# A change to a kernel

A Trainium2 kernel in raw Bass. Each change is traced through the code before it is run; then its result is given, and at the end why.

## The inputs

From the reference program:

~~~python
kernel_name = 'mk_decoder_postln_d1_seqx_r8_6ca796'
~~~

The reference program's inputs, by name, type and shape:

~~~text
x: float32 [32, 128, 128]
ctx_1024: float32 [32, 128, 128]
mask_BxS2_bf0: bool [32, 128]
L0_attn_wq: float32 [128, 128]
L0_attn_wk: float32 [128, 128]
L0_attn_wv: float32 [128, 128]
L0_attn_wo: float32 [128, 128]
L0_xattn_Wq: float32 [128, 128]
L0_xattn_bq: float32 [128]
L0_xattn_Wk: float32 [128, 128]
L0_xattn_bk: float32 [128]
L0_xattn_Wv: float32 [128, 128]
L0_xattn_bv: float32 [128]
L0_ffn_Wr: float32 [8, 128]
L0_ffn_br: float32 [8]
L0_ffn_W1: float32 [8, 512, 128]
L0_ffn_b1: float32 [8, 512]
L0_ffn_W2: float32 [8, 128, 512]
L0_ffn_b2: float32 [8, 128]
L0_ffn_gamma: float32 [128]
L0_ffn_beta: float32 [128]
~~~

## The kernel

This version passes the check below. Parts that the changes do not touch are left out, as marked.

~~~python
from contextlib import ExitStack
import concourse.bass as bass
from concourse import mybir
def decoder_layer(nc, x, ctx_1024, mask, wq, wk, wv, wo, Wq, bq, Wk, bk, Wv, bv,
                  Wr, br, W1, b1, W2, b2, gamma, beta, out):
    F32, BF16, F16 = mybir.dt.float32, mybir.dt.bfloat16, mybir.dt.float16
    U8, U32, I32 = mybir.dt.uint8, mybir.dt.uint32, mybir.dt.int32
    ALU, ACT, AX = mybir.AluOpType, mybir.ActivationFunctionType, mybir.AxisListType
    B, P, D = x.shape
    H, HD = 16, D // 16
    E, F = W1.shape[0], W1.shape[1]
    FC = F // P
    TB = 4
    T = B // TB
    NT = TB * P
    HS = 64
    HR = P // HS
    HG = H // HR
    X_SCALE = 8.0
    HP = 10
    NEG = -1e30
    ROUND = 1.5 * 2.0 ** 23
    A_STEPS, B_STEPS, C_STEPS = 84, 80, 96
    CREDIT = 16
    ctx = ExitStack()
    with ctx:
        def sb(name, shape, dt=F32):
            return ctx.enter_context(nc.sbuf_tensor(name, shape, dt))
        counters = []
        def sem(name):
            s = ctx.enter_context(nc.semaphore(name))
            counters.append(s)
            return s
        def after(eng, s, n):
            eng.wait_ge(s, n + CREDIT)
        def after_dma(eng, s, n):
            eng.wait_ge(s, 16 * (n + CREDIT))
        class Chain:
            def __init__(self, eng, s):
                self.eng, self.s, self.n, self.turn = eng, s, 0, 0
            def __call__(self, instruction):
                instruction.then_inc(self.s, 1)
                self.n += 1
            def settle(self):
                self.eng.wait_ge(self.s, self.n + self.turn)
        X = sb("X", [P, B, D])
        Y = sb("Y", [P, B, D])
# ... lines 48 to 55 left out
        W_T = sb("W_T", [P, 3, D])
# ... lines 57 to 75 left out
        b2_parts = sb("b2_parts", [3 * E, 3, D], BF16)
        ident = sb("ident", [P, P])
        ident16 = sb("ident16", [P, P], BF16)
        ones = sb("ones", [P, P])
# ... lines 80 to 88 left out
        PS = ctx.enter_context(nc.psum_tensor("PS", [P, 8, 512], F32))
        x_sq = ctx.enter_context(nc.semaphore("x_sq"))
        x_ms = ctx.enter_context(nc.semaphore("x_ms"))
        x_rms = ctx.enter_context(nc.semaphore("x_rms"))
        x_scaled = ctx.enter_context(nc.semaphore("x_scaled"))
        w1_in = ctx.enter_context(nc.semaphore("w1_in"))
        w_int_ready = ctx.enter_context(nc.semaphore("w_int_ready"))
        w_ready = ctx.enter_context(nc.semaphore("w_ready"))
        w_scaled = ctx.enter_context(nc.semaphore("w_scaled"))
        w_top_ready = ctx.enter_context(nc.semaphore("w_top_ready"))
        small_psum = ctx.enter_context(nc.semaphore("small_psum"))
        small_ready = ctx.enter_context(nc.semaphore("small_ready"))
        wT_psum = ctx.enter_context(nc.semaphore("wT_psum"))
        w_high = ctx.enter_context(nc.semaphore("w_high"))
        x0_in = ctx.enter_context(nc.semaphore("x0_in"))
        x_in = ctx.enter_context(nc.semaphore("x_in"))
        w_in = ctx.enter_context(nc.semaphore("w_in"))
        xw_in = ctx.enter_context(nc.semaphore("xw_in"))
        ffn_in = ctx.enter_context(nc.semaphore("ffn_in"))
        out_done = ctx.enter_context(nc.semaphore("out_done"))
        consts = ctx.enter_context(nc.semaphore("consts"))
        prep_pe = ctx.enter_context(nc.semaphore("prep_pe"))
        prep_dve = ctx.enter_context(nc.semaphore("prep_dve"))
        prep_act = ctx.enter_context(nc.semaphore("prep_act"))
        prep_pool = ctx.enter_context(nc.semaphore("prep_pool"))
        w_abs_ready = ctx.enter_context(nc.semaphore("w_abs_ready"))
        w_split = ctx.enter_context(nc.semaphore("w_split"))
        b1_psum = ctx.enter_context(nc.semaphore("b1_psum"))
        dve_chain = ctx.enter_context(nc.semaphore("dve_chain"))
        act_chain = ctx.enter_context(nc.semaphore("act_chain"))
        pool_chain = ctx.enter_context(nc.semaphore("pool_chain"))
        ssq1 = sb("ssq1", [P, B])
        amax1 = sb("amax1", [P, B])
        rms1 = sb("rms1", [P, B])
        clip1 = sb("clip1", [P, B])
        rec1 = sb("rec1", [P, B])
        s1 = sb("s1", [P, B])
        inv1 = sb("inv1", [P, B])
        inv1sq = sb("inv1sq", [P, B])
        w_qk = sb("w_qk", [P, 1])
        c_qk = sb("c_qk", [P, B])
        c_v = sb("c_v", [P, B])
        xq_f = sb("xq_f", [P, TB, D])
        xq = sb("xq", [P, TB, D], BF16)
        xqT = sb("xqT", [P, TB, P], BF16)
        qkv = sb("qkv", [P, 4, 3 * D])
        QK = sb("QK", [P, 4, 2, H, HS], BF16)
        QKT = sb("QKT", [P, 8, HG, P], BF16)
        prod1 = QK[:].rearrange("p a b c d -> p (a b c d)").bitcast(F32).rearrange("p (a b) -> p a b", a=2)
        prod2 = QKT[:].rearrange("p a b c -> p (a b c)").bitcast(F32).rearrange("p (a b) -> p a b", a=2)
        S1 = sb("S1", [P, H * H])
        S1m = sb("S1m", [P, 2, H])
        S1d = sb("S1d", [P, 2, H * H])
        E1 = sb("E1", [P, 2, H * H])
        E1sum = sb("E1sum", [P, 2, H])
        E1inv = sb("E1inv", [P, 4, H])
        hctx = sb("hctx", [P, 2, D])
        ysq = sb("ysq", [P, TB, D])
        ssq2 = sb("ssq2", [P, TB])
        ms2 = sb("ms2", [P, TB])
        amax2 = sb("amax2", [P, TB])
        rms2 = sb("rms2", [P, TB])
        clip2 = sb("clip2", [P, TB])
        rec2 = sb("rec2", [P, TB])
        s2 = sb("s2", [P, TB])
        f2 = sb("f2", [P, TB])
        yq_f = sb("yq_f", [P, TB, D])
        yq = sb("yq", [P, TB, D], BF16)
        yqT = sb("yqT", [P, TB, P], BF16)
        z1 = sb("z1", [P, TB, D])
        bn1 = sb("bn1", [P, TB, 6])
        mv1 = sb("mv1", [P, TB, 2])
        ve1 = sb("ve1", [P, TB])
        rstd1 = sb("rstd1", [P, TB])
        shuffle = nc.dram_tensor("shuffle", [B, H, P, HD], F32, kind="Internal").ap()
        xq_ready = sem("xq_ready")
        xqT_psum = sem("xqT_psum")
        xqT_ready = sem("xqT_ready")
        qkv_psum = sem("qkv_psum")
        qkv_ready = sem("qkv_ready")
        qk_prod = sem("qk_prod")
        s1_ready = sem("s1_ready")
        e1_ready = sem("e1_ready")
        av_prod = sem("av_prod")
        qk_share = sem("qk_share")
        av_share = sem("av_share")
        s_psum = sem("s_psum")
        hctx_psum = sem("hctx_psum")
        hctx_ready = sem("hctx_ready")
        shuffled = sem("shuffled")
        y_in = sem("y_in")
        ysq_ready = sem("ysq_ready")
        ms2_ready = sem("ms2_ready")
        rms2_ready = sem("rms2_ready")
        yq_ready = sem("yq_ready")
        yqT_psum = sem("yqT_psum")
        yqT_ready = sem("yqT_ready")
        wo_psum = sem("wo_psum")
        z1_ready = sem("z1_ready")
        ve1_ready = sem("ve1_ready")
        rstd1_ready = sem("rstd1_ready")
        x1_ready = sem("x1_ready")
        x1s = sb("x1s", [P, TB, D])
# ... lines 192 to 197 left out
        HO = 8 * (HD + 1)
        VF = 8 * (HO + HD + 1)
# ... lines 200 to 206 left out
        PT = W1_raw[:].rearrange("p (a h) q -> p a h q", a=2)
# ... lines 208 to 298 left out
        stored = sem("stored")
        def bc(ap, n):
            return ap.unsqueeze(2).broadcast_to((ap.shape[0], ap.shape[1], n))
        def batch(t, i):
            return bass.ds(TB * t + i, 1)
        def tile(t):
            return bass.ds(TB * t, TB)
# ... lines 306 to 321 left out
        def slots(j, side, first, end, by=1):
            return QK[:, j, side, :, 0:6 * HD].rearrange("p h (s d) -> p h s d", d=HD)[:, :, first:end:by, :]
        def heads(ap):
            return ap.rearrange("p (h d) -> p h d", h=H)
        def banks(a):
            return PS[:, 2 * a:2 * a + 2, :]
        def half_heads(ap, a):
            pat = "p (g r) q -> p r g q" if len(ap.shape) == 3 else "p (g r) -> p r g"
            return ap[:, 8 * a:8 * a + 8].rearrange(pat, r=HR)
        def qk_products(eng, i, first, end):
            n = end - first
            q = qkv[:, i, 0:D].rearrange("p (d h a) -> p d h a", a=1, d=HD)[:, :, first:end, :]
            k = qkv[:, i, D:2 * D].rearrange("p (d a t) -> p d a t", a=1, t=H)
            return eng.tensor_tensor(prod1[:, i % 2, :].rearrange("p (d h t) -> p d h t", d=HD, h=H)[:, :, first:end, :],
                                     q.broadcast_to((P, HD, n, H)), k.broadcast_to((P, HD, n, H)), ALU.mult)
        def av_products(eng, i, first, end):
            n = end - first
            a = E1[:, i % 2, H * first:H * end].rearrange("p (h t a) -> p t h a", a=1, t=H)
            v = qkv[:, i, 2 * D:].rearrange("p (t a d) -> p t a d", a=1, t=H)
            return eng.tensor_tensor(prod2[:, i % 2, :].rearrange("p (t h d) -> p t h d", t=H, h=H)[:, :, first:end, :],
                                     a.broadcast_to((P, H, n, HD)), v.broadcast_to((P, H, n, HD)), ALU.mult)
        expert_slots = {(0, 3): ((), (0,)), (1, 0): ((1,), (2,)), (1, 1): ((3,), (4,)), (1, 2): ((5,), (6,)),
                        (1, 3): ((7,), ())}
        W_BANKS = (5, 4)
        def experts_at(u, j, end):
            return expert_slots.get((u, j), ((), ()))[end] if isinstance(u, int) else ()
        def diagonal(b):
            return v_frame[:, b].rearrange("p a (n c) -> p a n c", n=8)[:, :, :, 0:HD + 1]
        NC = E * FC
        def prepared(g):
            return (1, g + 2) if g + 2 < E else (0, g + 2 - E)
        block = ctx.enter_context(nc.Block())
        def bcast_dma(eng, dst, src, s):
            eng.dma_start(dst, src.rearrange("(a n) -> a n", a=1).broadcast_to((P, src.shape[0]))).then_inc(s, 16)
# ... lines 356 to 399 left out
        def _(pool):
# ... lines 401 to 421 left out
            ch.settle()
            pool.tensor_tensor(sel[:], bc(diag[:, 0, :], P), sel[:], ALU.mult).then_inc(consts, 1)
            pool.memset(xa[:, :, D - 1], 1.0).then_inc(consts, 1)
            pool.wait_ge(x_ms, 1)
            pool.tensor_tensor(rms1[:, 0:TB], ssq1[:, 0:TB], half[:, 0:TB], ALU.pow).then_inc(x_rms, 1)
            def a_turn(u, parity, there):
                first = isinstance(u, int) and u == 0
                for j in range(TB):
                    k = TB * u + j
                    l, i = divmod(j - 1, TB)
                    if there(-l):
                        after(pool, qkv_ready, k)
                        after(pool, s1_ready, k - 2)
                        qk_products(pool, i, 0, HP).then_inc(qk_prod, 1)
                    l, i = divmod(j - 2, TB)
                    if there(-l):
                        after(pool, e1_ready, k - 1)
                        after(pool, hctx_ready, k - 3)
                        av_products(pool, i, 0, HP).then_inc(av_prod, 1)
                    if first and j == 2:
                        pool.wait_ge(x_ms, 2)
# ... lines 443 to 466 left out
            def b_turn(u, parity, there):
# ... lines 468 to 471 left out
                for j in range(TB):
                    k = TB * u + j
                    if there(0):
                        after(pool, split_ready, k)
                        after(pool, high_ready, k + 1)
                        for side in range(2):
                            ch(pool.tensor_tensor(heads(qk_rest[:, side]), heads(qk_f[:, j % 2, side]),
                                                  slots(j, side, 4, 5)[:, :, 0, :], ALU.subtract))
                        ch.settle()
                        pool.tensor_tensor(QK[:, j, 1, :, 6 * HD], ones[:, 0:H],
# ... lines 482 to 487 left out
                        for side, low in enumerate((5, 2)):
                            last = pool.tensor_tensor(slots(j, side, low, low + 1)[:, :, 0, :], heads(qk_rest[:, side]),
                                                      slots(j, side, 1, 2)[:, :, 0, :], ALU.subtract)
                            if side == 0:
                                ch(last)
# ... lines 493 to 497 left out
            def c_turn(u, parity, there):
                for n in range(NC):
                    if n % FC == 2:
                        split_tile, e = prepared(n // FC)
                        if there(split_tile):
# ... lines 503 to 508 left out
                            pool.tensor_tensor(x_lo[:, e % 4, :], xe[:, e % 2, :], x_hi[:, e % 4, :],
                                               ALU.subtract).then_inc(xsplit_ready, 1)
                    if n == 7 and there(2):
                        after(pool, ve3_ready, u - 1)
# ... lines 513 to 519 left out
        def _(pe):
            pe.wait_ge(consts, 7)
            pe.wait_ge(prep_dve, 1)
            pe.matmul(PS[:, 0, 0:4], ones[:], w_abs[:], start=True, stop=True).then_inc(prep_pe, 1)
            pe.transpose(PS[:, 1, 0:B], mask_f[:], ident[0:B, 0:B]).then_inc(prep_pe, 1)
            pe.wait_ge(w_int_ready, 1)
            for n in range(4):
# ... lines 527 to 529 left out
            def expert(g):
                if g >= 1:
                    pe.wait_ge(w_split, g)
                for n in range(4):
                    pe.transpose(PS[:, W_BANKS[0], n * P:(n + 1) * P], W1_raw[:, 4 * g + n, :], ident[:])
                    last = pe.transpose(PS[:, W_BANKS[1], n * P:(n + 1) * P],
                                        W2_raw[:, g, n * P:(n + 1) * P], ident[:])
                last.then_inc(wT_psum, 1)
            def a_turn(u, parity, there):
                for j in range(TB):
# ... lines 540 to 543 left out
                    if there(-l):
                        after(pe, av_prod, k - 2)
                        after(pe, av_share, k - 2)
                        after(pe, hctx_ready, k - 3)
                        for t in range(H):
                            last = pe.matmul(PS[:, 6, 0:D], ident[:], prod2[:, i % 2, D * t:D * (t + 1)],
                                             start=(t == 0), stop=(t == H - 1))
                        last.then_inc(hctx_psum, 1)
                    if j == 0 and there(0):
                        after(pe, xq_ready, u + 1)
                        after(pe, xqT_ready, u)
                        for i in range(TB):
                            last = pe.transpose(PS[:, 0, i * 64:i * 64 + 64].bitcast(BF16), xq[:, i, :], ident16[:])
                        last.then_inc(xqT_psum, 1)
                        after(pe, xqT_ready, u + 1)
                    if there(0):
                        after(pe, qkv_ready, k - 1)
                        pe.matmul(PS[:, 1 + j % 2, 0:3 * D], xqT[:, j, :],
                                  w_intT[:, 0:3, :].rearrange("p a d -> p (a d)"),
                                  start=True, stop=True).then_inc(qkv_psum, 1)
                    if j == 0 and there(2):
                        after(pe, yq_ready, u - 1)
                        after(pe, yqT_ready, u - 2)
                        for i in range(TB):
                            last = pe.transpose(PS[:, 3, i * 64:i * 64 + 64].bitcast(BF16), yq[:, i, :], ident16[:])
                        last.then_inc(yqT_psum, 1)
                    if j == 1 and there(2):
                        after(pe, yqT_ready, u - 1)
                        after(pe, z1_ready, u - 2)
                        for i in range(TB):
                            last = pe.matmul(PS[:, 4, i * D:(i + 1) * D], yqT[:, i, :], w_intT[:, 3, :],
                                             start=True, stop=True)
                        last.then_inc(wo_psum, 1)
                    l, i = divmod(j - 1, TB)
                    if there(-l) and i % 2 == 0:
                        after(pe, qk_prod, k)
                        after(pe, qk_share, k)
                        after(pe, s1_ready, k - 2)
                        for d in range(HD):
                            last = pe.matmul(PS[:, 7, 0:H * H], ident[:], prod1[:, 0, H * H * d:H * H * (d + 1)],
                                             start=(d == 0), stop=(d == HD - 1))
                        last.then_inc(s_psum, 1)
                    if isinstance(u, int) and u == 0:
                        if j == 0:
                            pe.wait_ge(w1_in, 16 * 4)
                            pe.transpose(PS[:, 3, 0:E * FC], b1_rows[:], ident[0:E * FC, 0:E * FC]).then_inc(b1_psum, 1)
                        if j == 2:
                            pe.wait_ge(w_ready, 1)
                            pe.transpose(PS[:, 3, 64:64 + E], Wr_raw[:], ident[0:E, 0:E])
                            pe.wait_ge(xw_in, 16 * 8)
                            for n in range(3):
                                last = pe.transpose(PS[:, 3, (n + 1) * D:(n + 2) * D], W_raw[:, n, :], ident[:])
                            last.then_inc(small_psum, 1)
                            pe.wait_ge(ffn_in, 16 * 4)
                    for g in experts_at(u, j, 1):
                        expert(g)
            turns(pe, 2, a_turn)
            after(pe, z1_ready, T)
            after(pe, qkv_ready, B)
            def b_turn(u, parity, there):
                if there(0):
                    after(pe, x1s_ready, u + 1)
                    after(pe, qT_ready, TB * u - 1)
                    for i in range(TB):
                        last = pe.transpose(PS[:, 4, i * P:(i + 1) * P], x1s[:, i, :], ident[:])
                    last.then_inc(x1T_psum, 1)
                    after_dma(pe, ctx_in, u + 1)
                    after(pe, kT_ready, TB * u - 1)
                    for i in range(TB):
                        last = pe.transpose(PS[:, 5, i * P:(i + 1) * P], cs[:, i, :], ident[:])
                    last.then_inc(cT_psum, 1)
                def spread(bank, j, side, ready):
                    for g in range(HG):
                        last = pe.transpose(PS[:, bank, g * 64:(g + 1) * 64].bitcast(BF16),
                                            QK[:, j, side, HR * g:HR * g + HR, :].rearrange("p h r -> p (h r)"),
                                            ident16[:])
                    last.then_inc(ready, 1)
                def half_scores(a, left, right, used, ready):
                    for g in range(HG // 2):
                        for r in range(HR):
                            rows = slice(HS * r, HS * r + used)
                            last = pe.matmul(PS[:, 2 * a + r, g * P:(g + 1) * P], left[rows, HG // 2 * a + g, :],
                                             right[rows, HG // 2 * a + g, :], start=True, stop=True)
                    last.then_inc(ready, 1)
                for j in range(TB):
# ... lines 629 to 645 left out
                    if there(-((j - 6) // TB)):
                        after(pe, outT_ready, k - 5)
                        for a in range(2):
                            last = pe.transpose(PS[:, 7, a * HO:(a + 1) * HO], outT[:, a * P:(a + 1) * P],
                                                ident[0:HO, 0:HO])
                        last.then_inc(out_psum, 1)
                    l, i = divmod(j - 3, TB)
                    if there(-l):
                        after(pe, m_ready, k - 2)
                        after(pe, qT_ready, k - 1 if there(-((j - 2) // TB)) else B)
                        after(pe, qmT_ready, k - 3)
                        spread(4, i, 0, qmT_psum)
# ... lines 658 to 662 left out
                    def half_outputs(a):
                        l, i = divmod(j - 5, TB)
                        if there(-l):
                            after(pe, p_ready, 2 * (k - 5) + a + 1)
                            after(pe, att_ready, k - 5)
                            after(pe, v_ready, k - 4)
                            for n in range(8):
                                last = pe.matmul(PS[0:HO, 7, a * P:(a + 1) * P], v_frame[:, i % 2, a, HO * n:HO * (n + 1)],
                                                 PT[:, i % 2, 8 * a + n, :], start=(n == 0), stop=(n == 7))
                            if a == 1:
                                last.then_inc(pv_psum, 1)
                    def half_shifted(a):
                        l, i = divmod(j - 4, TB)
                        if there(-l):
                            after(pe, qmT_ready, k - 3)
                            after(pe, max_done, 2 * (k - 2) + a + 1 if there(-((j - 2) // TB)) else 2 * B)
                            after(pe, p_ready, 2 * (k - 5) + a + 1)
                            half_scores(a, KT[:, i], QmT[:, i % 2], 6 * HD + 4, scoreT_psum)
# ... lines 681 to 690 left out
            def c_turn(u, parity, there):
                def down(n, lag):
                    i = NC * (u - lag) + n
                    after(pe, h_lo_ready, i + 1)
                    o = PS[:, 4 + (parity - lag) % 2, :]
                    pe.matmul(o, W2_hi[:, n, :], h_hi[:, n % 4, :], start=False, stop=False)
                    pe.matmul(o, W2_hi[:, n, :], h_lo[:, n % 4, :], start=False, stop=False)
                    pe.matmul(o, W2_lo[:, n, :], h_hi[:, n % 4, :], start=False,
                              stop=(n == NC - 1)).then_inc(down_done, 1)
                for n in range(NC):
# ... lines 701 to 729 left out
                    if n == 4 and there(2):
                        after(pe, oT_ready, u - 1)
                        after(pe, rwT_ready, u if there(1) else T)
                        for i in range(TB):
                            last = pe.transpose(PS[:, 7, i * D:(i + 1) * D], oT[:, i * P:(i + 1) * P], ident[:])
                        last.then_inc(y3_psum, 1)
                    if n == 8 and there(0):
# ... lines 737 to 739 left out
                        for i in range(TB):
                            last = pe.transpose(PS[:, 7, i * P:(i + 1) * P], xa[:, i, :], ident[:])
                        last.then_inc(xaT_psum, 1)
                    if n == 11 and there(0):
# ... lines 744 to 756 left out
        def _(act):
            def x_squares(first, end):
                for b in range(first, end):
                    last = act.activation(Y[:, b, :], X[:, b, :], ACT.Square, accum_out=ssq1[:, b:b + 1])
                last.then_inc(x_sq, 1)
# ... lines 762 to 769 left out
            def high_weights(g):
                act.wait_ge(wT_psum, g + 1)
                for n, hi in enumerate((W1_hi, W2_hi)):
                    last = act.activation(hi[:, FC * g:FC * g + FC, :].rearrange("p a d -> p (a d)"),
                                          PS[:, W_BANKS[n], :], ACT.Copy, scale=w_scale[:, n:n + 1])
                last.then_inc(w_high, 1)
            def a_turn(u, parity, there):
                for j in range(TB):
                    k = TB * u + j
                    l, i = divmod(j - 2, TB)
                    if there(-l):
                        after(act, s1_ready, k - 1)
                        after(act, av_prod, k - 3)
                        act.activation(E1[:, i % 2, :], S1d[:, i % 2, :], ACT.Exp,
                                       scale=c_qk[:, batch(u + l, i)]).then_inc(e1_ready, 1)
                    for g in experts_at(u, j, 0):
# ... lines 786 to 790 left out
                    if there(0):
                        after(act, qkv_psum, k + 1)
                        after(act, av_prod, k - 3)
                        after(act, s1_ready, k - 2)
                        act.copy(qkv[:, j, :], PS[:, 1 + j % 2, 0:3 * D]).then_inc(qkv_ready, 1)
                    if isinstance(u, int) and u == 0 and j == 1:
                        act.wait_ge(x_in, 16)
                        x_squares(TB, B)
                    if isinstance(u, int) and u == 0 and j == 3:
                        act.wait_ge(small_psum, 1)
                        act.copy(Wr_T[:], PS[:, 3, 64:64 + E])
                        act.copy(W_T[:].rearrange("p a d -> p (a d)"), PS[:, 3, D:4 * D]).then_inc(small_ready, 1)
                        act.wait_ge(w_scaled, 1)
                    for g in experts_at(u, j, 1):
                        high_weights(g)
                    if j == 3 and there(1):
                        after_dma(act, y_in, TB * u)
                        after(act, ms2_ready, u - 1)
                        for i in range(TB):
                            last = act.activation(ysq[:, i, :], Y[:, batch(u - 1, i), :], ACT.Square,
                                                  accum_out=ssq2[:, i:i + 1])
                        last.then_inc(ysq_ready, 1)
                    if j == 0 and there(2):
                        after(act, yqT_psum, u - 1)
                        after(act, wo_psum, u - 2)
                        act.copy(yqT[:].rearrange("p a d -> p (a d)"), PS[:, 3, 0:256].bitcast(BF16)).then_inc(yqT_ready, 1)
            turns(act, 2, a_turn)
            after(act, frames_clear, 1)
            def b_turn(u, parity, there):
                if there(0):
                    after(act, x1T_psum, u + 1)
                    after(act, proj_psum, TB * u)
                    act.copy(x1T[:].rearrange("p a d -> p (a d)"), PS[:, 4, :]).then_inc(x1T_ready, 1)
                    after(act, cT_psum, u + 1)
                    act.copy(cT[:].rearrange("p a d -> p (a d)"), PS[:, 5, :]).then_inc(cT_ready, 1)
                for j in range(TB):
                    k = TB * u + j
                    if there(-((j - 6) // TB)):
                        after(act, pv_psum, k - 5)
                        act.copy(outT, PS[0:HO, 7, 0:2 * P]).then_inc(outT_ready, 1)
                    if there(0):
# ... lines 832 to 841 left out
                    def half_exp(a):
                        l, i = divmod(j - 4, TB)
                        if there(-l):
                            after(act, scoreT_psum, 2 * (k - 4) + a + 1)
                            act.activation(half_heads(PT[:, i % 2], a), banks(a).rearrange("p r (g q) -> p r g q", q=P),
                                           ACT.Exp, scale=HD ** -0.5).then_inc(p_ready, 1)
# ... lines 848 to 885 left out
        def _(dve):
            ch = Chain(dve, dve_chain)
            step, settle = ch, ch.settle
            def settle_apart():
                settle()
                dve.memset(spare[:], 0.0)
            dve.wait_ge(w_in, 16 * 5)
            step(dve.tensor_copy(mask_f[:], mask8[:]))
            settle()
            dve.tensor_reduce(w_abs[:], w_raw[:], AX.X, ALU.add, apply_absolute_value=True).then_inc(prep_dve, 1)
            dve.wait_ge(x0_in, 16)
            step(dve.tensor_reduce(amax1[:, 0:TB], X[:, 0:TB, :], AX.X, ALU.max, apply_absolute_value=True))
            dve.wait_ge(x_sq, 1)
            dve.tensor_scalar(ssq1[:, 0:TB], ssq1[:, 0:TB], 1.0 / D, 1e-6, ALU.mult, ALU.add).then_inc(x_ms, 1)
            dve.wait_ge(prep_pe, 2)
            step(dve.tensor_scalar(w_mean[:], PS[:, 0, 0:4], 1.0 / (D * D), 1e-5, ALU.mult, ALU.max))
            step(dve.tensor_scalar(mask_neg[:], PS[:, 1, 0:B], NEG, None, ALU.mult))
            settle()
            step(dve.reciprocal(w_inv[:], w_mean[:]))
            settle()
            step(dve.tensor_tensor(w_t[:], w_raw[:], bc(w_inv[:], D), ALU.mult))
            settle()
            step(dve.tensor_scalar(w_t[:], w_t[:], ROUND, -ROUND, ALU.add, ALU.add))
            settle()
            dve.tensor_scalar(w_int[:], w_t[:], 1.0, -1.0, ALU.min, ALU.max).then_inc(w_int_ready, 1)
            step(dve.tensor_tensor(w_qk[:], w_mean[:, 0:1], w_mean[:, 1:2], ALU.mult))
            def x_scales(first, end):
                b = slice(first, end)
                step(dve.tensor_tensor(clip1[:, b], amax1[:, b], rms1[:, b], ALU.mult))
                settle()
                step(dve.tensor_scalar(clip1[:, b], clip1[:, b], 1e-5, None, ALU.max))
                settle()
                step(dve.reciprocal(rec1[:, b], clip1[:, b]))
# ... lines 919 to 927 left out
            def center_weights():
                dve.wait_ge(w1_in, 16 * 4)
                step(dve.tensor_tensor(W1_raw[:, :, 0:D - 1], W1_raw[:, :, 0:D - 1],
                                       W1_raw[:, :, D - 1:D].broadcast_to((P, E * FC, D - 1)), ALU.subtract))
                step(dve.tensor_scalar(Wr_raw[:, 0:D - 1], Wr_raw[:, 0:D - 1], Wr_raw[:, D - 1:D], None, ALU.subtract))
                settle()
                step(dve.tensor_copy(Wr_raw[:, D - 1:D], br_col[:]))
                dve.wait_ge(b1_psum, 1)
                dve.tensor_copy(W1_raw[:, :, D - 1], PS[:, 3, 0:E * FC]).then_inc(w_ready, 1)
            def largest_weights():
                dve.wait_ge(w_ready, 1)
                dve.wait_ge(ffn_in, 16 * 4)
                step(dve.tensor_reduce(w_top_abs[:, 0:1], W1_raw[:].rearrange("p a d -> p (a d)"), AX.X, ALU.max,
                                       apply_absolute_value=True))
                step(dve.tensor_reduce(w_top_abs[:, 1:2], W2_raw[:].rearrange("p a d -> p (a d)"), AX.X, ALU.max,
                                       apply_absolute_value=True))
                settle()
                dve.tensor_scalar(w_top_abs[:], w_top_abs[:], 1e-12, None, ALU.max).then_inc(w_abs_ready, 1)
            def weight_scales():
                dve.wait_ge(w_top_ready, 1)
# ... lines 948 to 950 left out
                for n, target in enumerate((4, 9)):
                    step(dve.tensor_scalar(scale_bits[:, n:n + 1], top_bits[:, n:n + 1], -1.0,
                                           float((254 + target) << 23), ALU.mult, ALU.add))
                settle()
                dve.tensor_scalar(b2_scale[:], w_scale[:, 0:1], w_scale[:, 1:2], X_SCALE, ALU.mult, ALU.mult
# ... lines 956 to 961 left out
                settle()
                step(dve.tensor_tensor(b2_rest[:, 0, :], b2_rep[:], b2_parts[:, 0, :], ALU.subtract))
                settle()
                step(dve.tensor_copy(b2_parts[:, 1, :], b2_rest[:, 0, :]))
                settle()
                step(dve.tensor_tensor(b2_rest[:, 1, :], b2_rest[:, 0, :], b2_parts[:, 1, :], ALU.subtract))
                settle()
                step(dve.tensor_copy(b2_parts[:, 2, :], b2_rest[:, 1, :]))
            def low_weights(g):
                dve.wait_ge(w_high, g + 1)
                for n, (hi, lo) in enumerate(((W1_hi, W1_lo), (W2_hi, W2_lo))):
                    last = dve.scalar_tensor_tensor(lo[:, FC * g:FC * g + FC, :].rearrange("p a d -> p (a d)"),
                                                    PS[:, W_BANKS[n], :], w_scale[:, n:n + 1],
                                                    hi[:, FC * g:FC * g + FC, :].rearrange("p a d -> p (a d)"),
                                                    ALU.mult, ALU.subtract)
                    if n == 0:
                        step(last)
                last.then_inc(w_split, 1)
            def norm_stats(z, bn, mv, ve, ready):
                for i in range(TB):
                    step(dve.bn_stats(bn[:, i, :], z[:, i, :]))
                settle_apart()
                for i in range(TB):
                    step(dve.bn_aggr(mv[:, i, :], bn[:, i, :]))
                settle()
                dve.tensor_scalar(ve[:], mv[:, :, 1], 1e-5, None, ALU.add).then_inc(ready, 1)
            def norm_apply(o, z, mv, rstd):
                for i in range(TB):
                    last = dve.tensor_scalar(o(i), z[:, i, :], mv[:, i, 0:1], rstd[:, i:i + 1], ALU.subtract, ALU.mult)
                    if i < TB - 1:
                        step(last)
                return last
            def a_turn(u, parity, there):
                first = isinstance(u, int) and u == 0
                for j in range(TB):
                    k = TB * u + j
                    l2, i2 = divmod(j - 2, TB)
                    if there(-l2):
                        after(dve, e1_ready, k - 3)
                        if i2 % 2 == 0:
                            after(dve, s_psum, 2 * u + j // 2)
                            s = PS[:, 7, 0:H * H]
                        else:
                            after(dve, qk_prod, k - 1)
                            s = S1[:]
                            step(dve.tensor_reduce(s, prod1[:, 1, :].rearrange("p (d a) -> p a d", d=HD),
                                                   AX.X, ALU.add))
                            settle()
                        s = s.rearrange("p (h t) -> p h t", h=H)
                        step(dve.tensor_reduce(S1m[:, i2 % 2, :], s, AX.X, ALU.max))
                        settle()
                        dve.tensor_tensor(S1d[:, i2 % 2, :].rearrange("p (h t) -> p h t", h=H), s,
                                          bc(S1m[:, i2 % 2, :], H), ALU.subtract).then_inc(s1_ready, 1)
                    if j == 0 and there(0):
                        after(dve, xqT_psum, u)
                        for i in range(TB):
                            step(dve.tensor_scalar(xq_f[:, i, :], X[:, batch(u, i), :], rms1[:, batch(u, i)],
                                                   s1[:, batch(u, i)], ALU.mult, ALU.mult))
                        settle()
                        dve.tensor_scalar(xq[:], xq_f[:], ROUND, -ROUND, ALU.add, ALU.add).then_inc(xq_ready, 1)
                    l1, i1 = divmod(j - 1, TB)
                    if there(-l1):
                        after(dve, qkv_ready, k)
                        qk_products(dve, i1, HP, H).then_inc(qk_share, 1)
                    if there(-l2):
                        after(dve, e1_ready, k - 1)
                        av_products(dve, i2, HP, H).then_inc(av_share, 1)
                        step(dve.tensor_reduce(E1sum[:, i2 % 2, :], E1[:, i2 % 2, :].rearrange("p (h t) -> p h t", h=H),
                                               AX.X, ALU.add))
                        settle()
                        step(dve.reciprocal(E1inv[:, i2, :], E1sum[:, i2 % 2, :]))
                    for g in experts_at(u, j, 0):
                        low_weights(g)
                    l3, i3 = divmod(j - 3, TB)
                    if there(-l3):
                        after(dve, hctx_psum, k - 2)
                        after_dma(dve, shuffled, k - 4)
                        dve.scalar_tensor_tensor(hctx[:, i3 % 2, :].rearrange("p (h d) -> p h d", h=H),
                                                 PS[:, 6, 0:D].rearrange("p (h d) -> p h d", h=H),
                                                 c_v[:, batch(u + l3, i3)], bc(E1inv[:, i3, :], HD),
                                                 ALU.mult, ALU.mult).then_inc(hctx_ready, 1)
                    if first and j == 1:
                        center_weights()
                        largest_weights()
                    if first and j == 2:
                        dve.wait_ge(x_in, 16)
                        step(dve.tensor_reduce(amax1[:, TB:B], X[:, TB:B, :], AX.X, ALU.max, apply_absolute_value=True))
                        dve.wait_ge(x_sq, 2)
                        dve.tensor_scalar(ssq1[:, TB:B], ssq1[:, TB:B], 1.0 / D, 1e-6, ALU.mult, ALU.add).then_inc(x_ms, 1)
                    if first and j == 3:
                        dve.wait_ge(x_rms, 2)
                        x_scales(TB, B)
                        weight_scales()
                    for g in experts_at(u, j, 1):
                        low_weights(g)
                    if j == 3 and there(1):
                        after_dma(dve, y_in, TB * u)
                        step(dve.tensor_reduce(amax2[:], Y[:, tile(u - 1), :], AX.X, ALU.max, apply_absolute_value=True))
                        after(dve, ysq_ready, u)
                        dve.tensor_scalar(ms2[:], ssq2[:], 1.0 / D, 1e-6, ALU.mult, ALU.add).then_inc(ms2_ready, 1)
                    if j == 0 and there(2):
                        after(dve, rms2_ready, u - 1)
                        after(dve, yqT_psum, u - 2)
                        step(dve.tensor_tensor(clip2[:], amax2[:], rms2[:], ALU.mult))
                        settle()
                        step(dve.tensor_scalar(clip2[:], clip2[:], 1e-5, None, ALU.max))
                        settle()
                        step(dve.reciprocal(rec2[:], clip2[:]))
                        step(dve.tensor_scalar(f2[:], clip2[:], 1.0 / 127, w_mean[:, 3:4], ALU.mult, ALU.mult))
                        settle()
                        step(dve.tensor_scalar(s2[:], rec2[:], 127.0, None, ALU.mult))
                        settle()
                        for i in range(TB):
                            step(dve.tensor_scalar(yq_f[:, i, :], Y[:, batch(u - 2, i), :], rms2[:, i:i + 1],
                                                   s2[:, i:i + 1], ALU.mult, ALU.mult))
                        settle()
                        dve.tensor_scalar(yq[:], yq_f[:], ROUND, -ROUND, ALU.add, ALU.add).then_inc(yq_ready, 1)
                    if j == 2 and there(2):
                        after(dve, wo_psum, u - 1)
                        for i in range(TB):
                            last = dve.scalar_tensor_tensor(z1[:, i, :], PS[:, 4, i * D:(i + 1) * D], f2[:, i:i + 1],
                                                            X[:, batch(u - 2, i), :], ALU.mult, ALU.add)
                            if i < TB - 1:
                                step(last)
# ... lines 1086 to 1088 left out
                    if j == 3 and there(2):
                        after(dve, rstd1_ready, u - 1)
                        norm_apply(lambda i: X[:, batch(u - 2, i), :], z1, mv1, rstd1).then_inc(x1_ready, 1)
            turns(dve, 2, a_turn, ch, A_STEPS)
            def b_turn(u, parity, there):
                for j in range(TB):
                    k = TB * u + j
                    def half_max(a):
                        if there(-((j - 2) // TB)):
                            after(dve, score_psum, 2 * (k - 2) + a + 1)
                            dve.tensor_reduce(half_heads(m2[:], a), banks(a).rearrange("p r (g t) -> p r g t", t=P),
                                              AX.X, ALU.max).then_inc(max_done, 1)
                    half_max(0)
                    if there(0):
# ... lines 1103 to 1105 left out
                        p = PS[:, 6, 0:3 * D].rearrange("p (a d) -> p a d", a=3)
                        step(dve.tensor_tensor(Va[:, TB * parity + j], p[:, 2], b_qkv[:, 2], ALU.add))
                        dve.tensor_tensor(qk_f[:, j % 2], p[:, 0:2], b_qkv[:, 0:2], ALU.add).then_inc(qkv_copied, 1)
                    l, i = divmod(j - 6, TB)
                    if there(-l):
                        after(dve, out_psum, k - 5)
                        o = PS[:, 7, 0:H * (HD + 1)].rearrange("p (h d) -> p h d", h=H)
                        step(dve.tensor_scalar(sum2[:], o[:, :, HD], 1e-30, None, ALU.max))
                        settle()
                        step(dve.reciprocal(rsum2[:], sum2[:]))
                        settle()
                        dve.tensor_tensor(att2[:, i, :].rearrange("p (h d) -> p h d", h=H), o[:, :, 0:HD],
                                          bc(rsum2[:], HD), ALU.mult).then_inc(att_ready, 1)
                    half_max(1)
                    l, i = divmod(j - 1, TB)
# ... lines 1121 to 1126 left out
                    if there(-l):
# ... lines 1128 to 1132 left out
                        settle()
                        step(dve.tensor_tensor(m_rest[:, 0], m_neg[:], parts3[:, :, 0], ALU.subtract))
                        settle()
                        step(dve.tensor_copy(parts3[:, :, 1], m_rest[:, 0]))
                        settle()
                        dve.tensor_tensor(parts3[:, :, 2], m_rest[:, 0], parts3[:, :, 1], ALU.subtract
                                          ).then_inc(m_ready, 1)
                    if j == 1 and there(2):
                        after(dve, att_ready, TB * (u - 1))
                        step(dve.tensor_tensor(z2[:], att2[:], X[:, tile(u - 2), :], ALU.add))
                        settle()
                        norm_stats(z2, bn2, mv2, ve2, ve2_ready)
                    if j == 3 and there(2):
                        after(dve, rstd2_ready, u - 1)
                        norm_apply(lambda i: X[:, batch(u - 2, i), :], z2, mv2, rstd2).then_inc(x2_ready, 1)
            turns(dve, 2, b_turn, ch, B_STEPS)
            after(dve, x2_ready, T)
            gb = gam[:].unsqueeze(1).broadcast_to((P, TB, D))
            be = bet[:].unsqueeze(1).broadcast_to((P, TB, D))
            def c_turn(u, parity, there):
                for n in range(NC):
                    if there(1):
                        after(dve, h_hi_ready, NC * (u - 1) + n + 1)
                        dve.scalar_tensor_tensor(h_lo[:, n % 4, :], PS[:, n % 4, :], 0.0, h_hi[:, n % 4, :],
                                                 ALU.max, ALU.subtract).then_inc(h_lo_ready, 1)
                    if n % FC == 1:
                        lag, e = prepared(n // FC)
# ... lines 1160 to 1168 left out
                    if n == 14 and there(0):
# ... lines 1170 to 1174 left out
                        settle()
                        dve.tensor_tensor(gap[:], top[:, :, 1], top[:, :, 0], ALU.subtract).then_inc(gap_ready, 1)
                    if n == 15 and there(0):
                        for i in range(TB):
# ... lines 1179 to 1208 left out
                    if n == 5 and there(2):
                        after(dve, y3_psum, u - 1)
                        dve.tensor_tensor(z3[:], PS[:, 7, :].rearrange("p (a d) -> p a d", a=TB), X[:, tile(u - 2), :],
                                          ALU.add).then_inc(z3_ready, 1)
                        after(dve, z3_ready, u - 1)
                        norm_stats(z3, bn3, mv3, ve3, ve3_ready)
# ... lines 1215 to 1233 left out
_INS = ["x", "ctx_1024", "mask_BxS2_bf0", "L0_attn_wq", "L0_attn_wk", "L0_attn_wv", "L0_attn_wo",
        "L0_xattn_Wq", "L0_xattn_bq", "L0_xattn_Wk", "L0_xattn_bk", "L0_xattn_Wv", "L0_xattn_bv",
        "L0_ffn_Wr", "L0_ffn_br", "L0_ffn_W1", "L0_ffn_b1", "L0_ffn_W2", "L0_ffn_b2", "L0_ffn_gamma", "L0_ffn_beta"]
def kernel(**inputs):
# ... lines 1238 to 1243 left out
    for name in _INS:
        a = _np.ascontiguousarray(inputs[name])
        arrays[f"in_{name}_dram"] = a
        args.append(nc.dram_tensor(f"in_{name}_dram", a.shape, _mybir.dt.from_np(a.dtype), kind="ExternalInput").ap())
    args.append(nc.dram_tensor("out_dram", inputs["x"].shape, _mybir.dt.float32, kind="ExternalOutput").ap())
# ... lines 1249 to 1252 left out
~~~

## The check

Each version is built for the chip and then run in the instruction-level simulator with its race detector on. The run must end, and the outputs must be finite and agree with the reference within bounds. A version can fail by a data race, a semaphore race, a deadlock, NaN or inf, wrong values, a read of memory that it has not written, or a refusal by the build. The simulator fills memory that was never written with NaN and refuses most reads of bytes that still belong to an earlier tile.

## Change 1, to the kernel above

~~~diff
--- before.py
+++ after.py
@@ -17,10 +17,10 @@
     HR = P // HS
     HG = H // HR
     X_SCALE = 8.0
-    HP = 10
+    HP = 14
     NEG = -1e30
     ROUND = 1.5 * 2.0 ** 23
-    A_STEPS, B_STEPS, C_STEPS = 84, 80, 96
+    A_STEPS, B_STEPS, C_STEPS = 112, 80, 96
     CREDIT = 16
     ctx = ExitStack()
     with ctx:
@@ -136,8 +136,8 @@
         QKT = sb("QKT", [P, 8, HG, P], BF16)
         prod1 = QK[:].rearrange("p a b c d -> p (a b c d)").bitcast(F32).rearrange("p (a b) -> p a b", a=2)
         prod2 = QKT[:].rearrange("p a b c -> p (a b c)").bitcast(F32).rearrange("p (a b) -> p a b", a=2)
-        S1 = sb("S1", [P, H * H])
-        S1m = sb("S1m", [P, 2, H])
+        S1 = sb("S1", [P, D])
+        S1m = sb("S1m", [P, H])
         S1d = sb("S1d", [P, 2, H * H])
         E1 = sb("E1", [P, 2, H * H])
         E1sum = sb("E1sum", [P, 2, H])
@@ -170,7 +170,6 @@
         s1_ready = sem("s1_ready")
         e1_ready = sem("e1_ready")
         av_prod = sem("av_prod")
-        qk_share = sem("qk_share")
         av_share = sem("av_share")
         s_psum = sem("s_psum")
         hctx_psum = sem("hctx_psum")
@@ -561,13 +560,13 @@
                         pe.matmul(PS[:, 1 + j % 2, 0:3 * D], xqT[:, j, :],
                                   w_intT[:, 0:3, :].rearrange("p a d -> p (a d)"),
                                   start=True, stop=True).then_inc(qkv_psum, 1)
-                    if j == 0 and there(2):
+                    if j == 1 and there(2):
                         after(pe, yq_ready, u - 1)
                         after(pe, yqT_ready, u - 2)
                         for i in range(TB):
                             last = pe.transpose(PS[:, 3, i * 64:i * 64 + 64].bitcast(BF16), yq[:, i, :], ident16[:])
                         last.then_inc(yqT_psum, 1)
-                    if j == 1 and there(2):
+                    if j == 2 and there(2):
                         after(pe, yqT_ready, u - 1)
                         after(pe, z1_ready, u - 2)
                         for i in range(TB):
@@ -575,12 +574,11 @@
                                              start=True, stop=True)
                         last.then_inc(wo_psum, 1)
                     l, i = divmod(j - 1, TB)
-                    if there(-l) and i % 2 == 0:
+                    if there(-l):
                         after(pe, qk_prod, k)
-                        after(pe, qk_share, k)
-                        after(pe, s1_ready, k - 2)
+                        after(pe, s1_ready, k - 1)
                         for d in range(HD):
-                            last = pe.matmul(PS[:, 7, 0:H * H], ident[:], prod1[:, 0, H * H * d:H * H * (d + 1)],
+                            last = pe.matmul(PS[:, 7, 0:D], ident[:], prod1[:, i % 2, H * H * d:H * H * d + D],
                                              start=(d == 0), stop=(d == HD - 1))
                         last.then_inc(s_psum, 1)
                     if isinstance(u, int) and u == 0:
@@ -810,7 +808,7 @@
                             last = act.activation(ysq[:, i, :], Y[:, batch(u - 1, i), :], ACT.Square,
                                                   accum_out=ssq2[:, i:i + 1])
                         last.then_inc(ysq_ready, 1)
-                    if j == 0 and there(2):
+                    if j == 1 and there(2):
                         after(act, yqT_psum, u - 1)
                         after(act, wo_psum, u - 2)
                         act.copy(yqT[:].rearrange("p a d -> p (a d)"), PS[:, 3, 0:256].bitcast(BF16)).then_inc(yqT_ready, 1)
@@ -998,20 +996,20 @@
                     l2, i2 = divmod(j - 2, TB)
                     if there(-l2):
                         after(dve, e1_ready, k - 3)
-                        if i2 % 2 == 0:
-                            after(dve, s_psum, 2 * u + j // 2)
-                            s = PS[:, 7, 0:H * H]
-                        else:
-                            after(dve, qk_prod, k - 1)
-                            s = S1[:]
-                            step(dve.tensor_reduce(s, prod1[:, 1, :].rearrange("p (d a) -> p a d", d=HD),
-                                                   AX.X, ALU.add))
-                            settle()
-                        s = s.rearrange("p (h t) -> p h t", h=H)
-                        step(dve.tensor_reduce(S1m[:, i2 % 2, :], s, AX.X, ALU.max))
-                        settle()
-                        dve.tensor_tensor(S1d[:, i2 % 2, :].rearrange("p (h t) -> p h t", h=H), s,
-                                          bc(S1m[:, i2 % 2, :], H), ALU.subtract).then_inc(s1_ready, 1)
+                        after(dve, qk_prod, k - 1)
+                        own = S1[:].rearrange("p (h t) -> p h t", t=H)
+                        summed = PS[:, 7, 0:D].rearrange("p (h t) -> p h t", t=H)
+                        less = S1d[:, i2 % 2, :].rearrange("p (h t) -> p h t", h=H)
+                        step(dve.tensor_reduce(S1[:], prod1[:, i2 % 2, :].rearrange("p (d a) -> p a d", d=HD)[:, D:2 * D, :],
+                                               AX.X, ALU.add))
+                        settle()
+                        step(dve.tensor_reduce(S1m[:, H // 2:H], own, AX.X, ALU.max))
+                        after(dve, s_psum, k - 1)
+                        step(dve.tensor_reduce(S1m[:, 0:H // 2], summed, AX.X, ALU.max))
+                        settle()
+                        step(dve.tensor_tensor(less[:, H // 2:H], own, bc(S1m[:, H // 2:H], H), ALU.subtract))
+                        dve.tensor_tensor(less[:, 0:H // 2], summed, bc(S1m[:, 0:H // 2], H), ALU.subtract
+                                          ).then_inc(s1_ready, 1)
                     if j == 0 and there(0):
                         after(dve, xqT_psum, u)
                         for i in range(TB):
@@ -1022,7 +1020,7 @@
                     l1, i1 = divmod(j - 1, TB)
                     if there(-l1):
                         after(dve, qkv_ready, k)
-                        qk_products(dve, i1, HP, H).then_inc(qk_share, 1)
+                        step(qk_products(dve, i1, HP, H))
                     if there(-l2):
                         after(dve, e1_ready, k - 1)
                         av_products(dve, i2, HP, H).then_inc(av_share, 1)
@@ -1059,7 +1057,7 @@
                         step(dve.tensor_reduce(amax2[:], Y[:, tile(u - 1), :], AX.X, ALU.max, apply_absolute_value=True))
                         after(dve, ysq_ready, u)
                         dve.tensor_scalar(ms2[:], ssq2[:], 1.0 / D, 1e-6, ALU.mult, ALU.add).then_inc(ms2_ready, 1)
-                    if j == 0 and there(2):
+                    if j == 1 and there(2):
                         after(dve, rms2_ready, u - 1)
                         after(dve, yqT_psum, u - 2)
                         step(dve.tensor_tensor(clip2[:], amax2[:], rms2[:], ALU.mult))
~~~

### Trace

1. The diff, hunk by hunk.
 - `HP` 10→14 and `A_STEPS` 84→112: head split between Pool and Vector, chain length.
 - `S1` becomes [P, D]; `S1m` becomes [P, H], a single buffer.
 - `qk_share` is removed.
 - PE: the `yq` transposes (bank 3) move from j=0 to j=1, and the wo matmuls (bank 4) from j=1 to j=2.
 - PE: score sums now run for every batch, columns 0:D of each d block, bank 7, with waits on `qk_prod` k and `s1_ready` k-1.
 - ACT: the `yqT` copy moves to j=1.
 - DVE: the score block is rewritten into an SBUF half and a PSUM half. `qk_products` becomes a chain step, and the `yq` block moves to j=1.

2. Shapes. `z3` reads all 512 columns of bank 7 as TB=4 by D, so D=128, H=16, HD=8 and H*H=256. QK holds 8192 bf16 per partition, or 4096 fp32, so each `prod1` half holds 2048 = 8·256. PE reads 256d to 256d+127, heads 0..7, and accumulates 128 fp32 columns in bank 7. DVE takes `[:, D:2 * D, :]`, columns 128..255, heads 8..15. `S1` holds 128 = 8·16, so `own` is [P,8,16], as are `summed` and each half of `less`; `bc(S1m[:, 0:H // 2], H)` is [P,8,16]. The two halves cover all 16 heads. `less[:, 0:H // 2]` has one PSUM input and one SBUF input, which the Trainium skill's PSUM page allows.

3. Does PE still need DVE's share? Pool writes heads 0..13 and DVE heads 14, 15. PE reads only 0..7, all Pool's, and `after(pe, qk_prod, k)` covers batch k-1. So dropping `qk_share` loses no producer.

4. Does DVE read heads 8..15 only after they are written? Heads 8..13 of batch k-2 need `qk_prod` at k-1, which is the wait printed. Heads 14, 15 come from its own `step(qk_products(dve, i1, HP, H))` one j earlier. The Trainium skill's VectorE page says program order does not make such a read safe, so a settle is needed in between. In a steady j, the E1sum `settle()` follows `qk_products` and covers it. In turn 0 at j=1 there is no batch k-2, so that settle is absent. But `if first and j == 1: center_weights()` holds a `settle()` after the step, and `largest_weights` another. At j=2, batch 0's E1sum exists and settles. In the drain turn, j=0 has both parts and j=1 has no new product. Closed.

5. Overwriting `prod1`. Pool at step k writes batch k-1 after `s1_ready` k-2, so batch k-3, the same slot, has finished. That batch's `s1_ready` came after DVE's `s_psum` wait, so PE's reads are over, and DVE's reduce of it was settled. DVE's own write to heads 14, 15 follows that same settled reduce. Closed.

6. Bank 7. Step k on PE writes batch k-1 after `s1_ready` k-1, meaning batch k-2 is complete. DVE at step k waits `s_psum` k-1, so PE's batch k-2 sum is complete. The first `summed` reader is chained and settled; the second carries `s1_ready`. Counts by hand: PE at u=0, j=1 makes `s_psum` 1 and DVE at j=2 needs 1; j=2 makes 2 and j=3 needs 2; at u=1, j=0, k=4, DVE needs 3, made at k=3. There is one increment per batch, so TB per turn, matching k-1.

7. Single-buffered `S1m` and `S1`. `S1`'s readers are chain steps, settled by the later E1sum settle. `S1m[:, 8:16]` was last read by a chained subtract, likewise settled. `S1m[:, 0:8]` was last read by the instruction carrying `s1_ready`, outside the chain. Is the next write ordered after it? In the same step DVE waits `after(dve, e1_ready, k - 1)`, and ACT's Exp for batch k-2 waited for that `s1_ready`. The path closes.

8. `S1d` has two writers, but only the later carries `s1_ready`. ACT reads both halves. The Trainium skill says VectorE is strict FIFO and the next op does not start until the pipe empties. The `s1_ready` increment fires on completion of the later subtract, so the earlier one is finished. The write into the slot also waits for `e1_ready` k-3, hence for batch k-4's read.

9. Chain count for a steady turn. Score block 4·4=16; `xq_f` 4; `qk_products` 4; E1sum and reciprocal 8; amax2 1; clip, clip, rec, f2, s2 and four `yq_f` 9; z1 3 and `norm_stats` 8; `norm_apply` 3. The sum is 56, and two turns give 112. The old code gives 6 instead of 16 and 0 instead of 4, so 42, doubled 84, which confirms the reading. `turns` is left out, as are the lines between z1 and its norm; the calibration with 84 leaves no steps hidden there.

10. Moved `yq` path, u=2 as first trip. DVE j=1 makes `yq`; PE j=1 transposes after `yq_ready` 1; ACT at the end of j=1 copies; PE j=2 waits `yqT_ready` 1 and fills bank 4; DVE j=2 waits `wo_psum` 1. Could this cycle with the score waits? PE j=1 stops for `yq` before its sum of batch k-1. DVE before `yq` at step k needs `s_psum` k-1 (PE step k-1), `hctx_psum` k-2 (PE step k, earlier) and `e1_ready` k-1 (ACT step k, before the copy). None needs PE's later part. At j=2 PE's wo needs only ACT's j=1, and its sum then needs DVE's j=2 score block, which precedes DVE's wait on `wo_psum`. No cycle. A middle turn has the same relations, and u=T+1 runs only the `there(2)` parts.

11. Reuse on that path. `yq` waits `yqT_psum` u-2, bank 3 waits `yqT_ready` u-2, `yqT` waits `wo_psum` u-2, and bank 4 waits `z1_ready` u-2. `amax2` is rewritten at j=3, still after j=1's settled read. Pool's rms2 lines are left out, but `ms2_ready` at j=3 follows the `yq` settle. Expert use of banks 4 and 5 ends in u=1, before `yq_ready` of u=2.

12. Startup. PE at (0,2) now waits for `s1_ready` 1, from DVE's j=2 block, which needs `s_psum` 1 from PE j=1. At (0,3) PE's sum needs `s1_ready` 2, whose DVE block precedes `low_weights(0)`; `expert(0)` follows the sum. No loop.

13. `qkv` reuse. ACT overwrites batch k-4's slot after `s1_ready` k-2; DVE's product of k-4 was settled by then. Its `av_products` are covered by PE's `av_share` k-2 wait before the matmul that raises `qkv_psum` k+1. Closed.

14. Weighing. No fault is found in the printed lines. The riskiest new access is DVE's reduce of heads 14, 15 in turn 0, closed by the `settle()` in `center_weights`. The remaining uncertainty is the omitted `turns` and Pool lines. The forecast is a pass.

Verdict before the run: it passes the check (chance of passing: 90 in 100).

### Result

The version passed the check.

## Why change 1 passed

A near version failed with a data race:

~~~text
PsumBankConflict: PSUM bank conflict (core 0): DVE READ(PS) and the earlier PE WRITE(PS) both use PSUM bank 7, partitions 0-31, and nothing orders them: the earlier instruction is PE instruction #30 and engine DVE is only synchronized with PE instructions through #21.
Prior Instruction I-1412 :  PE Matmult out=[dt.float32@PS_set+3584:[[4096, 128], [1, 128]]] in=[dt.float32@QK_set+3840:[[4096, 128], [1, 128]], dt.float32@ident_set:[[128, 128], [1, 128]]] start_tensor_calc=False stop_tensor_calc=True tile_size=(128, 128) tile_position=(0, 0)  update:S[s_psum]++1
[cut]
~~~

From that version to this one:

~~~diff
--- before.py
+++ after.py
@@ -577,5 +577,5 @@
                     if there(-l):
                         after(pe, qk_prod, k)
-                        after(pe, s1_ready, k - 2)
+                        after(pe, s1_ready, k - 1)
                         for d in range(HD):
                             last = pe.matmul(PS[:, 7, 0:D], ident[:], prod1[:, i % 2, H * H * d:H * H * d + D],
~~~

Bank 7 is the place that could break. The parent kernel summed only even batches there (`if there(-l) and i % 2 == 0`), so `after(pe, s1_ready, k - 2)` was enough: before batch k-1, bank 7 last held batch k-3, whose `s1_ready` count is k-2. Now every batch is summed into `PS[:, 7, 0:D]`, and the last user is batch k-2. Vector reads it twice, for `S1m[:, 0:H // 2]` and for `less[:, 0:H // 2]`. The first read is settled; the second carries `s1_ready`. `after(pe, s1_ready, k - 1)` therefore holds PE's next sum until both are done, and `after(dve, s_psum, k - 1)` orders the other direction.

The near version kept k-2. Its message names a PE write at PS+3584, which is bank 7 (7·512), reading QK+3840 = 2048 + 7·256: slot 1, the last d, with the `s_psum` increment. That is an odd batch's final matmul, likely batch 1, against Vector's read of the previous even batch. The gap from #21 to #30 is nine instructions: likely one qkv matmul and eight sums.

The deciding rule is in the message and in the PSUM page: a TensorE write and a VectorE read of one bank and quadrant must be ordered.

On a chip. No chip run of this version is shown, and a pass in the simulator leaves that open.

The trace in hindsight. The forecast was right. Step 6 decided it: "Step k on PE writes batch k-1 after `s1_ready` k-1, meaning batch k-2 is complete." Step 14 ranked the reduce of heads 14 and 15 as riskiest, but the near run broke at bank 7.
Step 8 is false in "the next op does not start until the pipe empties" as a ground for completion: the VectorE page adds that an op which is not held starts earlier, and both subtracts start in partition 0. Strict FIFO, quoted in the same step, is the ground left.
The counts 56, 42, 112 and 84 recount correctly.
The pass settles, for the simulator, the doubts left by the omitted `turns` and Pool lines in steps 9, 11 and 14.

To carry over. When a PSUM bank that was refilled every second batch is refilled every batch, recompute the writer's wait so that it covers the last reader of the immediately preceding batch.
